# A change to a kernel

A Trainium2 kernel in raw Bass. Each change is traced through the code before it is run; then its result is given, and at the end why.

## The inputs

The reference program's inputs, by name, type and shape:

~~~text
x: float32 [32, 256, 128]
adj: float32 [32, 256, 256]
L0_gnn_w_se: float32 [3, 128]
L0_gnn_b_se: float32 [3]
L0_gnn_conv1_w: float32 [128, 128, 1]
L0_gnn_bn1_g: float32 [128]
L0_gnn_bn1_b: float32 [128]
L0_gnn_bn1_m: float32 [128]
L0_gnn_bn1_v: float32 [128]
L0_gnn_conv2_w: float32 [128, 128, 17]
L0_gnn_bn2_g: float32 [128]
L0_gnn_bn2_b: float32 [128]
L0_gnn_bn2_m: float32 [128]
L0_gnn_bn2_v: float32 [128]
L0_gnn_w_msg: float32 [128, 128]
L0_gnn_b_msg: float32 [128]
L0_gnn_w_ih: float32 [384, 256]
L0_gnn_b_ih: float32 [384]
L0_gnn_w_hh: float32 [384, 128]
L0_gnn_b_hh: float32 [384]
L1_gnn_eps: float32 [1]
L1_gnn_W1: float32 [128, 256]
L1_gnn_b1: float32 [256]
L1_gnn_W2: float32 [256, 128]
L1_gnn_b2: float32 [128]
~~~

## The kernel

This version passes the check below. Parts that the changes do not touch are left out, as marked.

~~~python
import concourse.bass as bass
from concourse import mybir
from contextlib import ExitStack
F32 = mybir.dt.float32
F32R = mybir.dt.float32r
ALU = mybir.AluOpType
ACT = mybir.ActivationFunctionType
BN_EPS = 1e-5
LN_EPS = 1e-5
def build_program(nc, x, adj, w_se, b_se, conv1_w, bn1_g, bn1_b, bn1_m, bn1_v, conv2_w, bn2_g, bn2_b, bn2_m,
                  bn2_v, w_msg, b_msg, w_ih, b_ih, w_hh, b_hh, eps, W1, b1, W2, b2, out):
    B, N, D = x.shape
    HID = W1.shape[1]
    TAPS = conv2_w.shape[2]
    P = 128
    BP = 2
    PAIRS = B // BP
    QUADS = PAIRS // 2
    M = N // 2
    T = BP * N
    TILES = T // P
    PAD = TAPS // 2
    J = N // 4
    JP = J + 5
    HP = 4 * JP
# ... lines 26 to 28 left out
    HALF = 4 * J
    AHEAD = 3
    RING, NAT_RING, T_RING = 4, 3, 5
    SQ = 32
# ... lines 33 to 52 left out
    GATE_R, GATE_Z, GATE_N = range(3)
# ... lines 54 to 57 left out
    BN1, BN2, BIH, BHH, B1 = 0, 4, 8, 11, 14
    VECS = 16
# ... lines 60 to 62 left out
    with ExitStack() as ctx:
        def sb(name, shape, dt=F32):
            return ctx.enter_context(nc.sbuf_tensor(name, shape, dt))
        def sem(name):
            return ctx.enter_context(nc.semaphore(name))
        ps = ctx.enter_context(nc.psum_tensor("ps", [P, 8, 512], F32))
        CV, A1, DA, DB, GR, GNH, GNI, GZ = range(8)
        ident = sb("ident", [P, P])
        conv1_nat = sb("conv1_nat", [P, D])
        late = sb("late", [P, D * TAPS])
# ... lines 73 to 79 left out
        cols = sb("cols", [P, VECS])
# ... lines 81 to 88 left out
        gin2 = sb("gin2", [P, 2, D])
# ... lines 90 to 96 left out
        b_rs = sb("b_rs", [P, 1])
        b_zs = sb("b_zs", [P, 1])
# ... lines 99 to 102 left out
        b2_row = sb("b2_row", [P, D])
        diag = sb("diag", [P, P])
        minus_half = sb("minus_half", [P, 2 * TILES])
        ln_eps = sb("ln_eps", [P, 2 * TILES])
# ... lines 107 to 109 left out
        xT = [sb(f"xT{k}", [P, T]) for k in range(T_RING)]
# ... lines 111 to 114 left out
        last_y2 = g1[:, 0:T].rearrange("c (t f) -> c t f", f=D)
# ... lines 116 to 132 left out
        hidden = sb("hidden", [P, 2, T])
# ... lines 134 to 141 left out
        r_t = sb("r_t", [P, T])
        z_t = sb("z_t", [P, T])
        ghn = sb("ghn", [P, T])
        u = sb("u", [P, T])
        n_t = sb("n_t", [P, T])
        d = sb("d", [P, T])
        yT = sb("yT", [P, T])
        st = sb("st", [P, 2 * TILES, 6])
        mean = sb("mean", [P, 2 * TILES])
        half = sb("half", [P, 2 * TILES])
        sq = sb("sq", [P, 2 * TILES])
        var = sb("var", [P, 2 * TILES])
# ... lines 154 to 159 stand in the diff
        h_hi = sb("h_hi", [P, T], F32R)
        h_lo = sb("h_lo", [P, T], F32R)
        h_plain = v_t[:].rearrange("c v j -> c (v j)")[:, 0:T]
        ident_zero = sem("ident_zero")
        ident_ready = sem("ident_ready")
# ... lines 165 to 200 left out
        out_free = [sem(f"out_free{k}") for k in range(2)]
# ... lines 202 to 211 left out
        r_done = sem("r_done")
        z_done = sem("z_done")
        n_done = sem("n_done")
        y_turned = sem("y_turned")
        agg_done = sem("agg_done")
        hidden0_done = sem("hidden0_done")
        hidden1_done = sem("hidden1_done")
        gin_done = sem("gin_done")
# ... lines 220 to 225 left out
        exp_ready = sem("exp_ready")
# ... lines 227 to 230 left out
        ghn_ready = sem("ghn_ready")
        r_tanh = sem("r_tanh")
        z_tanh = sem("z_tanh")
        n_ready = sem("n_ready")
        x1_ready = sem("x1_ready")
        h_hi_ready = sem("h_hi_ready")
        h_copied = sem("h_copied")
        hidden_ready = sem("hidden_ready")
        out_ready = sem("out_ready")
# ... lines 240 to 253 left out
        u_done = sem("u_done")
        w_ready = sem("w_ready")
        e_ready = sem("e_ready")
        y_ready = sem("y_ready")
        last_d_ready = sem("last_d_ready")
        ln_stats = sem("ln_stats")
        ln_sums = sem("ln_sums")
        ln_terms = sem("ln_terms")
# ... lines 262 to 267 stand in the diff
        lr_built = sem("lr_built")
        d_ready = sem("d_ready")
# ... lines 270 to 275 stand in the diff
        def tile_range(piece):
            return range(2 * piece[0], 2 * (piece[0] + piece[1]))
        def columns_of(piece):
            return slice(N * piece[0], N * (piece[0] + piece[1]))
        def y_bank(n, piece):
            if piece == WHOLE:
                return A1 if n == PAIRS - 1 else GR
            return (GR, CV)[piece[0]]
        def agg_bank(n, piece):
            if piece == WHOLE:
                return GNH if n == PAIRS - 1 else A1
            return (GNI, GZ)[piece[0]]
        def hidden_psum(piece, h):
            if piece == WHOLE:
                return ps[:, DA + h, :]
            return ps[:, ((GNH, GR), (DA, DB))[piece[0]][h], 0:N]
# ... lines 292 to 308 stand in the diff
        assert sum(n for _, _, n in WAVES) == BLOCKS
        def wave_of(block_):
            return 1 + max(n for n, (_, first, _) in enumerate(WAVES) if first <= block_)
        STEPS = 6
        def turn_bank(k):
            return {1: GNH, 2: GR}.get(k, A1)
        POINT_BANK = {minus(0): CV, plus(0): GNI, minus(1): GNH, plus(1): CV, minus(2): GNI, plus(2): CV, INF: GNH}
        def conv1_bank(k):
            if k < AHEAD:
                return GNI if k == 0 else GR
            return CV if k % 2 == 0 else GNI
        def out_tile(i):
            return out_nat[i % 2]
        block = ctx.enter_context(nc.Block())
        @block.sync
        def _(sp):
            def load_x(k):
                if k >= NAT_RING:
                    sp.wait_ge(x_turned, k - NAT_RING + 1)
                sp.dma_start(x_nat[k % NAT_RING][:], x_pairs[k]).then_inc(x_loaded[k % NAT_RING], 16)
            def load_adj(i):
                if i >= 2:
                    sp.wait_ge(adj_turned, i - 1)
                for k in range(P // SQ):
                    for b in range(BP):
                        dst = adj_sq[i % 2][k * SQ:(k + 1) * SQ, b].rearrange("n t (r c) -> n t r c", c=SQ)
                        sp.dma_start(dst, adj_squares[i, k, :, b]).then_inc(adj_loaded[i % 2], 16)
            def store(i):
                sp.wait_ge(out_ready, i + 1)
                sp.dma_start(out_pairs[i], out_tile(i)[:].rearrange("p (b t) d -> p b t d", b=BP))\
                    .then_inc(out_free[i % 2], 16)
            load_x(0)
            sp.dma_start(conv1_nat[:], conv1_w.rearrange("o i k -> o (i k)")).then_inc(conv1_loaded, 16)
            for k, vector in enumerate((bn1_v, bn1_g, bn1_b, bn1_m)):
                sp.dma_start(vecs[BN1 + k:BN1 + k + 1, :], vector.unsqueeze(0)).then_inc(vecs_loaded, 16)
            load_x(1)
            sp.dma_start(msg_nat[:], w_msg).then_inc(msg_loaded, 16)
            sp.dma_start(se_nat[:], w_se).then_inc(msg_loaded, 16)
            load_x(2)
            sp.dma_start(hh_nat[:], w_hh.rearrange("(g o) i -> o g i", g=3)).then_inc(hh_loaded, 16)
            load_adj(0)
            sp.dma_start(ih_nat[:], w_ih.rearrange("(g o) i -> o g i", g=3)).then_inc(ih_loaded, 16)
            sp.dma_start(gin1[:], W1).then_inc(gin_loaded, 16)
            sp.dma_start(gin2[:], W2.rearrange("(h p) d -> p h d", h=2)).then_inc(gin_loaded, 16)
# ... lines 353 to 355 left out
            for i in range(PAIRS):
                if i + AHEAD + NAT_RING < PAIRS:
                    load_x(i + AHEAD + NAT_RING)
                if i + 2 < PAIRS:
                    load_adj(i + 2)
# ... lines 361 to 368 stand in the diff
                sp.wait_ge(out_free[k], 16 * (QUADS + k))
        @block.gpsimd
        def _(pool):
            pool.memset(ident[:], 0.0).then_inc(ident_zero, 1)
# ... lines 373 to 378 left out
            pool.memset(ln_eps[:, LN1_SLOTS], 4 * LN_EPS)
# ... lines 380 to 383 left out
            pool.memset(minus_half[:], -0.5).then_inc(consts_ready, 1)
            for dst, vector in ((bse_row, b_se), (bmsg_row, b_msg), (b2_row, b2), (eps_col, eps)):
                pool.dma_start(dst[:], vector.partition_broadcast(P)).then_inc(rows_loaded, 16)
# ... lines 387 to 392 left out
            pool.tensor_tensor(bn_r[:], bn_t[:], minus_half[:, 0:2], ALU.pow).then_inc(bn_rsqrt, 1)
            pool.wait_ge(bn_ready, 1)
            pool.tensor_tensor(ls[:].rearrange("c p a -> c (p a)"), bn_scale[:, 1:2].to_broadcast([P, 6]),
                               lambdas[:].rearrange("c p a -> c (p a)"), ALU.mult).then_inc(ls_ready, 1)
            def build_lr(k):
                hi, lo = lr[:, :, 0:3], lr[:, :, 6:9]
                if k >= 1:
                    pool.wait_ge(lr_turned, k)
                pool.wait_ge(s_ready, k + 1)
                pool.tensor_tensor(s_sq[:], s_nat[:], s_nat[:], ALU.mult)
                pool.tensor_tensor(lr[:, :, 12:15], s_nat[:], s_nat[:], ALU.mult)
                pool.tensor_copy(hi, s_nat[:]).then_inc(s_hi_ready, 1)
                pool.wait_ge(s_hi_ready, k + 1)
                pool.tensor_tensor(lo, s_nat[:], hi.bitcast(F32), ALU.subtract)
                pool.tensor_tensor(lr[:, :, 15:18], s_sq[:], lr[:, :, 12:15].bitcast(F32),
                                   ALU.subtract).then_inc(s_lo_ready, 1)
                pool.tensor_copy(lr[:, :, 3:6], hi.bitcast(F32))
                for at in (0, 6):
                    pool.tensor_scalar(lr[:, :, S_PAD + at:S_PAD + at + 3], hi.bitcast(F32), -2.0, 0.0,
                                       ALU.mult, ALU.add)
                pool.wait_ge(s_lo_ready, k + 1)
                pool.tensor_tensor(lr[:, :, S_PAD + 18:S_PAD + 24], lr[:, :, 12:18].bitcast(F32),
                                   zeros[:], ALU.add)
                pool.tensor_copy(lr[:, :, 9:12], lo.bitcast(F32))
                for at in (3, 9):
                    ins = pool.tensor_scalar(lr[:, :, S_PAD + at:S_PAD + at + 3], lo.bitcast(F32), -2.0, 0.0,
                                             ALU.mult, ALU.add)
                ins.then_inc(lr_built, 1)
            def scale_shift(n, slots):
                pool.wait_ge(ln_terms, n)
                pool.tensor_tensor(neg_mean[:, slots], mean[:, slots], minus_half[:, slots], ALU.mult)
                pool.wait_ge(ln_var, n)
                pool.tensor_tensor(rstd[:, slots], var[:, slots], minus_half[:, slots], ALU.pow).then_inc(ln_rstd, 1)
# ... lines 426 to 436 stand in the diff
            pool.wait_ge(gin_loaded, 16 * 2)
# ... lines 438 to 461 stand in the diff
            for k, vector in enumerate((bn2_v, bn2_g, bn2_b, bn2_m)):
                act.dma_start(vecs[BN2 + k:BN2 + k + 1, :], vector.unsqueeze(0)).then_inc(vecs_loaded, 16)
            for at, vector in ((BIH, b_ih), (BHH, b_hh), (B1, b1)):
                n = vector.shape[0] // P
                act.dma_start(vecs[at:at + n, :], vector.rearrange("(k c) -> k c", k=n)).then_inc(vecs_loaded, 16)
            def copy_x(k):
                bank = turn_bank(k)
                act.wait_ge(x_turned, k + 1)
                act.activation(x_hi[k % RING][:], ps[:, bank, :], ACT.Copy).then_inc(x_hi_ready, 1)
                act.activation(xT[k % T_RING][:], ps[:, bank, :], ACT.Copy).then_inc(xT_ready, 1)
            def first_conv_out(k):
# ... lines 473 to 476 left out
                src = ps[:, conv1_bank(k), :].rearrange("c (b n) -> c b n", b=BP)
                dst = hs[:, at * HP:(at + BP) * HP].rearrange("c (b n) -> c b n", b=BP)[:, :, PAD:PAD + N]
                act.activation(dst, src, ACT.Relu, bias=bn_shift[:, 0:1], scale=bn_scale[:, 0:1])\
                    .then_inc(h1_ready, 1)
            def shift_x(k):
# ... lines 482 to 484 left out
                act.activation(yc[(k // 2) % 2][:, k % 2, :], xT[k % T_RING][:], ACT.Identity,
                               bias=bn_shift[:, 1:2]).then_inc(xs_ready, 1)
# ... lines 487 to 517 left out
            def conv_first(i):
                act.wait_ge(conv_added, i // 2 + 1)
                if i >= 1:
                    act.wait_ge(z_done, i)
                act.activation(xc_hi[:], yc[(i // 2) % 2][:, i % 2, :], ACT.Relu).then_inc(xc_hi_ready, 1)
            def xn_first(i):
                act.wait_ge(xn_done, i + 1)
                act.activation(xn_hi[:], ps[:, GNI, :], ACT.Copy).then_inc(xn_hi_ready, 1)
            def gate_hidden(i):
                act.wait_ge(xgate_done, i + 1)
                act.activation(ghn[:], ps[:, GNH, :], ACT.Identity, bias=cols[:, BHH + GATE_N:BHH + GATE_N + 1])\
                    .then_inc(ghn_ready, 1)
            def reset_gate(i):
                act.wait_ge(r_done, i + 1)
                act.activation(r_t[:], ps[:, GR, :], ACT.Tanh, bias=b_rs[:], scale=0.5).then_inc(r_tanh, 1)
            def update_gate(i):
# ... lines 534 to 547 stand in the diff
            def agg_first(n):
                act.wait_ge(agg_done, n)
                act.activation(h_hi[:], ps[:, A1, :], ACT.Copy).then_inc(h_hi_ready, 1)
            def agg_copy(n, piece=WHOLE):
# ... lines 552 to 563 stand in the diff
                if i >= 2:
                    act.wait_ge(out_free[i % 2], 16 * (i // 2))
                for t in range(TILES):
                    ins = act.activation(out_tile(i)[:, t, :], y2[:, t, :], ACT.Identity,
                                         bias=shift[:, TILES + t:TILES + t + 1],
                                         scale=rstd[:, TILES + t:TILES + t + 1])
                ins.then_inc(out_ready, 1)
            def copy_wave(n):
                bank, first, blocks = WAVES[n]
# ... lines 573 to 576 left out
            act.activation(conv1_hi[:], ps[:, GZ, 0:P], ACT.Copy).then_inc(conv1_hi_ready, 1)
            copy_x(0)
            act.wait_ge(vecs_turned, 1)
            act.activation(cols[:], ps[:, CV, 0:VECS], ACT.Copy).then_inc(cols_ready, 1)
# ... lines 581 to 587 left out
            act.activation(msgse[:, 0:P + 3], ps[:, GZ, 0:P + 3], ACT.Copy).then_inc(msgse_ready, 1)
# ... lines 589 to 606 left out
            for i in range(PAIRS - 1):
                q, even = i // 2, i % 2 == 0
                ahead = q + 1 if not even and q + 1 < QUADS else None
# ... lines 610 to 660 left out
                reset_gate(i)
                if ahead is not None:
                    v_first(ahead, 2)
                update_gate(i)
                if message(i) is not None:
                    relu_msg(message(i))
            last = PAIRS - 1
            conv_first(last)
            exponential(last)
# ... lines 670 to 694 stand in the diff
                dve.wait_ge(xT_ready, k + 1)
                dve.tensor_tensor(x_lo[k % RING][:], ps[:, turn_bank(k), :], x_hi[k % RING][:].bitcast(F32),
                                  ALU.subtract).then_inc(x_ready, 1)
            def split_wave(n):
                bank, first, blocks = WAVES[n]
                dve.wait_ge(w_hi_ready, n + 1)
                dve.tensor_tensor(w_lo[:, first:first + blocks, :], ps[:, bank, 0:blocks * P],
                                  w_hi[:, first:first + blocks, :].bitcast(F32), ALU.subtract).then_inc(w_split, 1)
            def padded(tile, at, n=2):
                return tile[:, at:at + 4 * VN].rearrange("c (j s) -> c j s", s=4)[:, :, 0:n]
            def v_pair(q, a, step):
# ... lines 706 to 710 left out
                dve.scalar_tensor_tensor(v_t[:, minus(a), :], ev[:, :, 0], -ALPHAS[a], ev[:, :, 1],
                                         ALU.mult, ALU.add).then_inc(v_ready, 1)
            def v_unit_first(q):
# ... lines 714 to 717 left out
                dve.tensor_tensor(ev[:], ev[:], padded(hs, 0), ALU.add).then_inc(v_step, 1)
            def v_differences(q):
                dve.tensor_tensor(g1[:], hs[:, 2:2 + GLEN], hs[:, 0:GLEN], ALU.subtract).then_inc(v_step, 1)
# ... lines 721 to 788 left out
            def turn_adj(i):
                dve.wait_ge(adj_loaded[i % 2], 16 * (P // SQ) * BP * (i // 2 + 1))
                if i < 2:
                    dve.wait_ge(u_ready, 3)
                else:
                    dve.wait_ge(agg_done, i - 1)
                dve.transpose(adjT[i % 2][:].rearrange("c b n -> c (b n)"),
                              adj_sq[i % 2][:].rearrange("c b t n -> c (b t n)")).then_inc(adj_turned, 1)
            def mask(i):
                dve.wait_ge(adj_turned, i + 1)
                dve.wait_ge(exp_ready, i + 1)
                if i >= 1:
                    dve.wait_ge(xn_done, i)
                dve.tensor_tensor(amask[:], adjT[i % 2][:], expd[:], ALU.mult).then_inc(amask_ready, 1)
# ... lines 803 to 813 left out
            def new_gate(i):
                dve.wait_ge(r_tanh, i + 1)
                dve.wait_ge(ghn_ready, i + 1)
                dve.scalar_tensor_tensor(u[:], r_t[:], 1.0, ghn[:], ALU.add, ALU.mult).then_inc(u_done, 1)
                dve.wait_ge(n_done, i + 1)
                dve.wait_ge(u_done, i + 1)
                dve.scalar_tensor_tensor(u[:], u[:], 0.5, ps[:, GNI, :], ALU.mult, ALU.add).then_inc(w_ready, 1)
            def state_out(i):
                dve.wait_ge(z_tanh, i + 1)
                dve.wait_ge(d_ready, i + 1)
                dve.scalar_tensor_tensor(d[:], z_t[:], 1.0, d[:], ALU.add, ALU.mult).then_inc(e_ready, 1)
# ... lines 825 to 834 stand in the diff
                dve.wait_ge(y2_ready, n)
# ... lines 836 to 843 stand in the diff
                dve.tensor_tensor(var[:, slots], st[:, slots, 2], st[:, slots, 5], ALU.add).then_inc(ln_sums, 1)
# ... lines 845 to 851 stand in the diff
                    .then_inc(ln_var, 1)
            def agg_second(n):
                dve.wait_ge(h_hi_ready, n)
                dve.tensor_tensor(h_lo[:], ps[:, A1, :], h_hi[:].bitcast(F32), ALU.subtract).then_inc(h_ready, 1)
            def ln2_residual(n, piece=WHOLE):
                ts = tiles_of(piece)
                dve.wait_ge(gin_done, n)
                dve.wait_ge(x1b_ready, n)
                src = ps[:, out_bank(piece), :].rearrange("c (t f) -> c t f", t=TILES)[:, ts]
                dve.tensor_tensor((y2 if piece == WHOLE else last_y2)[:, ts], src, x1b[:, ts], ALU.add)\
                    .then_inc(y2_ready, 1)
# ... lines 863 to 870 left out
            dve.tensor_tensor(parts_unit[1], taps[:, :, :, 3], taps[:, :, :, 1], ALU.add).then_inc(tap_terms, 1)
# ... lines 872 to 875 left out
            dve.tensor_tensor(u_unit[0], parts_unit[0], parts_unit[1], ALU.subtract).then_inc(u_ready, 1)
# ... lines 877 to 921 left out
            for i in range(PAIRS - 1):
                q, even = i // 2, i % 2 == 0
                ahead = q + 1 if not even and q + 1 < QUADS else None
# ... lines 925 to 966 left out
                else:
# ... lines 968 to 972 left out
                    if ahead is not None:
                        conv_sum(ahead, 0)
                    conv_second(i)
                    if ahead is not None:
                        v_other(ahead, 2)
                new_gate(i)
                if message(i) is not None:
                    message_out(message(i))
                if ahead is not None:
                    v_second(ahead, 2)
                if i >= 1:
# ... lines 984 to 1030 stand in the diff
                pe.matmul(dst, w_hi[:, block_, :], moving_hi, start=start, stop=False)
                pe.matmul(dst, w_hi[:, block_, :], moving_lo, start=False, stop=False)
                return pe.matmul(dst, w_lo[:, block_, :], moving_hi, start=False, stop=stop)
            def gate_product(bank, source, g, moving_hi, moving_lo, start, stop):
                return split_product(ps[:, bank, :], GATE[source] + g, moving_hi[:], moving_lo[:], start, stop)
            def point(q, v):
# ... lines 1037 to 1039 left out
                dst = ps[:, POINT_BANK[v], 0:HALF].rearrange("c (b j) -> c b j", b=4)
# ... lines 1041 to 1044 left out
            def point_minus(q, a):
# ... lines 1046 to 1051 left out
                elif a == 1:
                    if i >= 0:
                        pe.wait_ge(ghn_ready, i + 1)
                    else:
                        pe.wait_ge(rows_ready, 1)
                elif a == 2 and i >= 1:
                    pe.wait_ge(w_ready, i)
                point(q, minus(a)).then_inc(minus_done, 1)
            def point_plus(q, a):
                i = 2 * q + (-1 if a == 0 else 0)
                if q == 0:
                    pe.wait_ge(w_split, wave_of(point_block(plus(a), 3)))
                if a == 0 and i < 0:
                    pe.wait_ge(h1_ready, 1)
                elif a == 0 and i >= 1:
                    pe.wait_ge(w_ready, i)
                elif a == 1:
                    pe.wait_ge(minus_copied, 3 * q + 1)
                    if q >= 1 and 2 * q + 2 < PAIRS:
                        pe.wait_ge(h1_ready, 2 * q + 3)
                elif a == 2:
                    pe.wait_ge(pm_ready, 3 * q + 2)
                point(q, plus(a)).then_inc(plus_done, 1)
# ... lines 1075 to 1080 left out
            def turn_wave(n):
                bank, first, blocks = WAVES[n]
# ... lines 1083 to 1128 left out
            def first_conv(k):
# ... lines 1130 to 1136 left out
                dst, hi, lo = ps[:, conv1_bank(k), :], x_hi[k % RING][:], x_lo[k % RING][:]
# ... lines 1138 to 1202 left out
            def conv_gates(i):
                pe.wait_ge(xc_ready, i + 1)
                for g, bank, done in ((GATE_R, GR, r_done), (GATE_N, GNI, n_done), (GATE_Z, GZ, z_done)):
                    gate_product(bank, FROM_CONV, g, xc_hi, xc_lo, False, True).then_inc(done, 1)
# ... lines 1207 to 1212 left out
            def neighbours(i):
                pe.wait_ge(msg_ready, i + 1)
                pe.wait_ge(amask_ready, i + 1)
                if i % 2 == 0 and head(i) is not None:
# ... lines 1217 to 1219 left out
                batch_products(WHOLE, GNI, msg[i % 2], amask).then_inc(xn_done, 1)
            def turn_y(n, piece=WHOLE):
                bank = y_bank(n, piece)
                pe.wait_ge(y_ready, n)
                for t in tile_range(piece):
# ... lines 1225 to 1231 stand in the diff
                    if head(i + 1) is not None:
                        pe.wait_ge(x_ready, head(i + 1) + 1)
                    elif i >= 1:
                        pe.wait_ge(y2_ready, i)
                batch_products(piece, bank, x1, adjT[i % 2]).then_inc(agg_done, 1)
            def gin_hidden(n, i):
                pe.wait_ge(gin_split, 1)
                pe.wait_ge(h_ready, n)
                pe.wait_ge(exp_ready, i + 1)
                for h, done in ((0, hidden0_done), (1, hidden1_done)):
                    dst, out_cols = hidden_psum(WHOLE, h), slice(h * P, (h + 1) * P)
                    pe.matmul(dst, gin1_hi[:, out_cols], h_hi[:], start=True, stop=False)
                    pe.matmul(dst, gin1_hi[:, out_cols], h_lo[:], start=False, stop=False)
                    pe.matmul(dst, gin1_lo[:, out_cols], h_hi[:], start=False, stop=True).then_inc(done, 1)
            def plain_hidden(n, h, piece=WHOLE):
# ... lines 1247 to 1262 stand in the diff
            pe.wait_ge(conv1_loaded, 16)
            pe.transpose(ps[:, GZ, 0:P], conv1_nat[:], ident[:]).then_inc(conv1_turned, 1)
            turn_x(0)
            pe.wait_ge(vecs_loaded, 16 * 11)
            pe.transpose(ps[:, CV, 0:VECS], vecs[:], ident[0:VECS, 0:VECS]).then_inc(vecs_turned, 1)
# ... lines 1268 to 1276 left out
            pe.transpose(ps[:, GZ, P:P + 3], se_nat[:], ident[0:3, 0:3]).then_inc(msgse_turned, 1)
# ... lines 1278 to 1295 left out
            for i in range(PAIRS - 1):
                q, even = i // 2, i % 2 == 0
                ahead = q + 1 if not even and q + 1 < QUADS else None
                if i >= 1:
                    turn_lr(i)
                if even:
# ... lines 1302 to 1307 stand in the diff
                    pe.wait_ge(h1_ready, 3)
                    turn_wave(6)
                distances(i)
                if head(i) is not None:
                    turn_x(head(i))
                if i == 0:
                    pe.wait_ge(hh_loaded, 16)
                    pe.wait_ge(w_split, 6)
# ... lines 1316 to 1322 stand in the diff
                    first_conv(head(i))
                if i == 0:
                    turn_wave(8)
                    pe.wait_ge(ih_loaded, 16)
                    pe.wait_ge(x_ready, AHEAD + 1)
                    turn_wave(9)
                if even:
                    point_plus(q, 2)
# ... lines 1331 to 1333 left out
                if i == 0:
                    pe.wait_ge(exp_ready, 1)
# ... lines 1336 to 1355 left out
            last = PAIRS - 1
            hi, lo = x_hi[last % RING], x_lo[last % RING]
            distances(last)
            x_gates(last)
            pe.wait_ge(r_tanh, last)
            gate_product(GR, FROM_X, GATE_R, hi, lo, True, False)
            pe.wait_ge(y2_ready, last - 1)
            turn_y(last)
            pe.wait_ge(xc_ready, PAIRS)
            pe.wait_ge(w_ready, last)
            for g, bank in ((GATE_R, GR), (GATE_N, GNI), (GATE_Z, GZ)):
                gate_product(bank, FROM_CONV, g, xc_hi, xc_lo, g == GATE_N, False)
            pe.wait_ge(msg_ready, PAIRS)
# ... lines 1369 to 1386 stand in the diff
                for h in range(2):
                    plain_hidden(PAIRS + k, h, HALVES[k])
            for k in range(BP):
                gin_out(PAIRS + k, HALVES[k])
# ... lines 1391 to 1410 left out
~~~

## The check

Each version is built for the chip and then run in the instruction-level simulator with its race detector on. The run must end, and the outputs must be finite and agree with the reference within bounds. A version can fail by a data race, a semaphore race, a deadlock, NaN or inf, wrong values, a read of memory that it has not written, or a refusal by the build. The simulator fills memory that was never written with NaN and refuses most reads of bytes that still belong to an earlier tile.

## Change 1, to the kernel above

~~~diff
--- before.py
+++ after.py
@@ -154,6 +154,7 @@
         rstd = sb("rstd", [P, 2 * TILES])
         shift = sb("shift", [P, 2 * TILES])
         neg_mean = sb("neg_mean", [P, 2 * TILES])
+        moments = sb("moments", [P, TILES, 2])
         x1 = sb("x1", [P, TILES, D])
         mix_x1 = x1[:].rearrange("c t f -> c (t f)")
         mix = (yT[:, 0:2 * P], u[:, 0:2 * P], mix_x1[:, 0:2 * P], mix_x1[:, 2 * P:4 * P])
@@ -262,6 +263,11 @@
         ln_var = sem("ln_var")
         h_ready = sem("h_ready")
         y2_ready = sem("y2_ready")
+        tail_stats = sem("tail_stats")
+        tail_moments = sem("tail_moments")
+        tail_var = sem("tail_var")
+        tail_x1_ready = sem("tail_x1_ready")
+        tail_hidden_ready = sem("tail_hidden_ready")
         last_out_ready = sem("last_out_ready")
         s_hi_ready = sem("s_hi_ready")
         s_lo_ready = sem("s_lo_ready")
@@ -270,6 +276,7 @@
         ln_rstd = sem("ln_rstd")
         ln_shift = sem("ln_shift")
         x1b_ready = sem("x1b_ready")
+        tail_rstd = sem("tail_rstd")
         WHOLE, HALVES = (0, BP), ((0, 1), (1, 1))
         def tiles_of(piece):
             return slice(2 * piece[0], 2 * (piece[0] + piece[1]))
@@ -292,17 +299,16 @@
         def out_bank(piece):
             return A1 if piece == WHOLE else (GNI, GZ)[piece[0]]
         LN1_SLOTS, LN2_SLOTS, BOTH_SLOTS = slice(0, TILES), slice(TILES, 2 * TILES), slice(0, 2 * TILES)
-        def half_slots(piece):
-            return slice(2 * piece[0], 2 * (piece[0] + piece[1]))
         def head(i):
             return i + AHEAD if i + AHEAD < PAIRS else None
         def message(i):
             return i + 2 if i + 2 < PAIRS else None
         def ln_slots(i):
             return BOTH_SLOTS if i >= 2 else LN1_SLOTS
-        TAIL_LN1 = [PAIRS + k for k in range(BP)]
-        TAIL_LN2_WHOLE = PAIRS + BP
-        TAIL_LN2 = [PAIRS + BP + 1 + k for k in range(BP)]
+        TAIL_LN1_WHOLE = 1
+        TAIL_LN1 = [2 + k for k in range(BP)]
+        TAIL_LN2 = [2 + BP + k for k in range(BP)]
+        TAIL_JOINT_LN2 = PAIRS
         WAVES = [(DA, UNIT, 4), (CV, W16, 1), (DB, UNIT + 4, 4), (A1, DOUBLE, 4), (GZ, DOUBLE + 4, 4),
                  (GZ, HALVED, 4), (GR, HALVED + 4, 4), (GZ, GATE[FROM_X], 3), (GR, INF_TAPS, 4),
                  (A1, GATE[FROM_NMP], 3), (DA, GATE[FROM_CONV], 3)]
@@ -361,8 +367,8 @@
                 if i >= 2:
                     store(i - 2)
             store(PAIRS - 2)
-            for k, ready in enumerate((out_ready, last_out_ready)):
-                sp.wait_ge(ready, (PAIRS, 1)[k])
+            for k in range(BP):
+                sp.wait_ge(last_out_ready, k + 1)
                 sp.dma_start(out_pairs[PAIRS - 1][:, k], out_tile(PAIRS - 1)[:, 2 * k:2 * k + 2, :])\
                     .then_inc(out_free[(PAIRS - 1) % 2], 16)
             for k in range(2):
@@ -426,11 +432,9 @@
                 pool.wait_ge(ln_rstd, n)
                 pool.tensor_tensor(shift[:, slots], neg_mean[:, slots], rstd[:, slots], ALU.mult)\
                     .then_inc(ln_shift, 1)
-            def add_b2(n, piece=WHOLE):
-                ts = tiles_of(piece)
+            def add_b2(n):
                 pool.wait_ge(x1_ready, n)
-                pool.tensor_tensor(x1b[:, ts], x1[:, ts],
-                                   b2_row[:].unsqueeze(1).to_broadcast([P, 2 * piece[1], D]), ALU.add)\
+                pool.tensor_tensor(x1b, x1[:], b2_row[:].unsqueeze(1).to_broadcast([P, TILES, D]), ALU.add)\
                     .then_inc(x1b_ready, 1)
             pool.wait_ge(rows_loaded, 16 * 4)
             build_lr(0)
@@ -438,24 +442,36 @@
             pool.tensor_copy(gin1_hi[:], gin1[:]).then_inc(gin_hi_ready, 1)
             pool.wait_ge(gin_hi_ready, 1)
             pool.tensor_tensor(gin1_lo[:], gin1[:], gin1_hi[:].bitcast(F32), ALU.subtract).then_inc(gin_split, 1)
-            for i in range(PAIRS):
+            for i in range(PAIRS - 1):
                 if i >= 1:
                     scale_shift(i, ln_slots(i))
-                if i + 1 < PAIRS:
-                    build_lr(i + 1)
+                build_lr(i + 1)
                 if i >= 1:
                     add_b2(i)
-                if i + 1 < PAIRS:
-                    pool.wait_ge(n_ready, i + 1)
-                    pool.tensor_tensor(d[:], xT[i % T_RING][:], n_t[:], ALU.subtract).then_inc(d_ready, 1)
-            for k in range(BP):
-                scale_shift(TAIL_LN1[k], tiles_of(HALVES[k]))
+                pool.wait_ge(n_ready, i + 1)
+                pool.tensor_tensor(d[:], xT[i % T_RING][:], n_t[:], ALU.subtract).then_inc(d_ready, 1)
+            def tail_scale(n, piece):
+                ts = tiles_of(piece)
+                pool.wait_ge(tail_var, n)
+                pool.tensor_tensor(rstd[:, ts], moments[:, ts, 1], minus_half[:, ts], ALU.pow).then_inc(tail_rstd, 1)
+            def tail_b2(n, piece):
+                ts = tiles_of(piece)
+                pool.wait_ge(tail_x1_ready, n)
+                pool.tensor_tensor(x1b[:, ts], x1[:, ts],
+                                   b2_row[:].unsqueeze(1).to_broadcast([P, 2 * piece[1], D]), ALU.add)\
+                    .then_inc(x1b_ready, 1)
+            tail_scale(TAIL_LN1_WHOLE, WHOLE)
+            pool.wait_ge(y2_ready, PAIRS - 2)
+            tail_b2(TAIL_LN1_WHOLE, WHOLE)
+            scale_shift(PAIRS - 1, LN2_SLOTS)
+            for k in range(BP):
+                tail_scale(TAIL_LN1[k], HALVES[k])
             pool.wait_ge(y2_ready, PAIRS - 1)
             for k in range(BP):
-                add_b2(PAIRS + k, HALVES[k])
-            scale_shift(TAIL_LN2_WHOLE, LN2_SLOTS)
-            for k in range(BP):
-                scale_shift(TAIL_LN2[k], half_slots(HALVES[k]))
+                tail_b2(TAIL_LN1[k], HALVES[k])
+            scale_shift(TAIL_JOINT_LN2, LN2_SLOTS)
+            for k in range(BP):
+                tail_scale(TAIL_LN2[k], HALVES[k])
         @block.scalar
         def _(act):
             act.dma_start(conv2_nat, conv2_w).then_inc(conv2_loaded, 16)
@@ -534,14 +550,24 @@
                 act.wait_ge(z_done, i + 1)
                 act.activation(z_t[:], ps[:, GZ, :], ACT.Tanh, bias=b_zs[:], scale=-0.5).then_inc(z_tanh, 1)
                 act.wait_ge(w_ready, i + 1)
-                for piece in (WHOLE,) if i + 1 < PAIRS else HALVES:
-                    cs = columns_of(piece)
-                    act.activation(n_t[:, cs], u[:, cs], ACT.Tanh, bias=cols[:, BIH + GATE_N:BIH + GATE_N + 1])\
-                        .then_inc(n_ready, 1)
-            def ln1_apply(n, ln, piece=WHOLE):
-                bank = y_bank(n, piece)
+                act.activation(n_t[:], u[:], ACT.Tanh, bias=cols[:, BIH + GATE_N:BIH + GATE_N + 1]).then_inc(n_ready, 1)
+            def last_reset(k):
+                cs = columns_of(HALVES[k])
+                act.wait_ge(r_done, PAIRS)
+                act.activation(r_t[:, cs], ps[:, GR, cs], ACT.Tanh, bias=b_rs[:], scale=0.5).then_inc(r_tanh, 1)
+            def last_update(k):
+                cs = columns_of(HALVES[k])
+                act.wait_ge(z_done, PAIRS)
+                act.activation(z_t[:, cs], ps[:, GZ, cs], ACT.Tanh, bias=b_zs[:], scale=-0.5).then_inc(z_tanh, 1)
+            def last_new(k):
+                cs = columns_of(HALVES[k])
+                act.wait_ge(w_ready, PAIRS + k)
+                act.activation(n_t[:, cs], u[:, cs], ACT.Tanh, bias=cols[:, BIH + GATE_N:BIH + GATE_N + 1])\
+                    .then_inc(n_ready, 1)
+            def ln1_apply(n, ln):
+                bank = y_bank(n, WHOLE)
                 act.wait_ge(ln_shift, ln)
-                for t in tile_range(piece):
+                for t in range(TILES):
                     ins = act.activation(x1[:, t, :], ps[:, bank, t * P:(t + 1) * P], ACT.Identity,
                                          bias=shift[:, t:t + 1], scale=rstd[:, t:t + 1])
                 ins.then_inc(x1_ready, 1)
@@ -552,12 +578,11 @@
                 cs = columns_of(piece)
                 act.wait_ge(agg_done, n)
                 act.activation(h_plain[:, cs], ps[:, agg_bank(n, piece), cs], ACT.Copy).then_inc(h_copied, 1)
-            def gin_relu(n, piece=WHOLE):
-                cs = columns_of(piece)
+            def gin_relu(n):
                 act.wait_ge(hidden0_done, n)
-                act.activation(hidden[:, 0, cs], hidden_psum(piece, 0), ACT.Relu, bias=cols[:, B1:B1 + 1])
+                act.activation(hidden[:, 0, :], hidden_psum(WHOLE, 0), ACT.Relu, bias=cols[:, B1:B1 + 1])
                 act.wait_ge(hidden1_done, n)
-                act.activation(hidden[:, 1, cs], hidden_psum(piece, 1), ACT.Relu, bias=cols[:, B1 + 1:B1 + 2])\
+                act.activation(hidden[:, 1, :], hidden_psum(WHOLE, 1), ACT.Relu, bias=cols[:, B1 + 1:B1 + 2])\
                     .then_inc(hidden_ready, 1)
             def ln2_apply(i, ln):
                 act.wait_ge(ln_shift, ln)
@@ -670,25 +695,22 @@
             gate_hidden(last)
             act.wait_ge(xn_done, PAIRS)
             act.activation(xn_hi[:], ps[:, CV, :], ACT.Copy).then_inc(xn_hi_ready, 1)
-            ln1_apply(last, last)
-            reset_gate(last)
-            update_gate(last)
             agg_copy(last)
+            for k in range(BP):
+                last_reset(k)
+            for k in range(BP):
+                last_new(k)
+                last_update(k)
+            gin_relu(last)
             ln2_apply(last - 2, last)
-            gin_relu(last)
-            for k in range(BP):
-                ln1_apply(PAIRS + k, TAIL_LN1[k], HALVES[k])
             for k in range(BP):
                 agg_copy(PAIRS + k, HALVES[k])
             for k in range(BP):
-                gin_relu(PAIRS + k, HALVES[k])
-            ln2_apply(PAIRS - 2, TAIL_LN2_WHOLE)
-            act.wait_ge(ln_shift, TAIL_LN2[0])
-            act.wait_ge(out_free[(PAIRS - 1) % 2], 16 * ((PAIRS - 1) // 2))
-            for t in tile_range(HALVES[0]):
-                ins = act.activation(out_tile(PAIRS - 1)[:, t, :], last_y2[:, t, :], ACT.Identity,
-                                     bias=shift[:, t:t + 1], scale=rstd[:, t:t + 1])
-            ins.then_inc(out_ready, 1)
+                cs = columns_of(HALVES[k])
+                act.wait_ge(hidden0_done, PAIRS + k)
+                act.activation(hidden[:, 0, cs], hidden_psum(HALVES[k], 0), ACT.Relu, bias=cols[:, B1:B1 + 1])\
+                    .then_inc(hidden_ready, 1)
+            ln2_apply(PAIRS - 2, TAIL_JOINT_LN2)
         @block.vector
         def _(dve):
             def split_x(k):
@@ -825,10 +847,10 @@
                 dve.wait_ge(e_ready, i + 1)
                 dve.scalar_tensor_tensor(yT[:], xT[i % T_RING][:], 4.0, d[:], ALU.mult, ALU.subtract)\
                     .then_inc(y_ready, 1)
-            def ln1_tiles(n, piece=WHOLE):
-                bank = y_bank(n, piece)
+            def ln1_tiles(n):
+                bank = y_bank(n, WHOLE)
                 dve.wait_ge(y_turned, n)
-                for t in tile_range(piece):
+                for t in range(TILES):
                     ins = dve.bn_stats(st[:, t, :], ps[:, bank, t * P:(t + 1) * P])
                 return ins
             def ln2_tiles(n):
@@ -836,8 +858,7 @@
                 for t in range(TILES):
                     ins = dve.bn_stats(st[:, TILES + t, :], y2[:, t, :])
                 return ins
-            def join_halves(n, slots, ins, eps_slots=None):
-                eps_slots = eps_slots or slots
+            def join_halves(n, slots, ins):
                 ins.then_inc(ln_stats, 1)
                 dve.wait_ge(ln_stats, n)
                 dve.tensor_tensor(half[:, slots], st[:, slots, 1], st[:, slots, 4], ALU.subtract)
@@ -845,7 +866,7 @@
                 dve.tensor_tensor(mean[:, slots], st[:, slots, 1], st[:, slots, 4], ALU.add)
                 dve.wait_ge(ln_sums, n)
                 dve.tensor_tensor(sq[:, slots], half[:, slots], half[:, slots], ALU.mult)
-                dve.scalar_tensor_tensor(var[:, slots], var[:, slots], 1.0 / D, ln_eps[:, eps_slots],
+                dve.scalar_tensor_tensor(var[:, slots], var[:, slots], 1.0 / D, ln_eps[:, slots],
                                          ALU.mult, ALU.add).then_inc(ln_terms, 1)
                 dve.wait_ge(ln_terms, n)
                 dve.scalar_tensor_tensor(var[:, slots], sq[:, slots], 0.25, var[:, slots], ALU.mult, ALU.add)\
@@ -984,47 +1005,82 @@
                     ln2_residual(i)
             last = PAIRS - 1
             conv_second(last)
+            turn_adj(last)
             state_out(last - 1)
-            ln2_tiles(last - 1)
-            ins = ln1_tiles(last)
-            turn_adj(last)
+            def tail_variance(n, piece, tile, eps):
+                ts = tiles_of(piece)
+                for t in tile_range(piece):
+                    ins = dve.bn_stats(st[:, t, :], tile(t))
+                ins.then_inc(tail_stats, 1)
+                dve.wait_ge(tail_stats, n)
+                for t in tile_range(piece):
+                    ins = dve.bn_aggr(moments[:, t, :], st[:, t, :])
+                ins.then_inc(tail_moments, 1)
+                dve.wait_ge(tail_moments, n)
+                dve.tensor_scalar(moments[:, ts, 1], moments[:, ts, 1], eps, None, ALU.add).then_inc(tail_var, 1)
+            def tail_apply(n, piece, dst, src):
+                dve.wait_ge(tail_rstd, n)
+                for t in tile_range(piece):
+                    ins = dve.tensor_scalar(dst[:, t, :], src(t), moments[:, t, 0:1], rstd[:, t:t + 1],
+                                            ALU.subtract, ALU.mult)
+                return ins
+            def y_tiles(n, piece):
+                return lambda t: ps[:, y_bank(n, piece), t * P:(t + 1) * P]
+            dve.wait_ge(y_turned, last)
+            tail_variance(TAIL_LN1_WHOLE, WHOLE, y_tiles(last, WHOLE), 4 * LN_EPS)
             mask(last)
-            join_halves(last, BOTH_SLOTS, ins)
             adj_diagonal(last)
+            dve.wait_ge(agg_done, last - 1)
+            dve.wait_ge(x1b_ready, last - 1)
+            tail_apply(TAIL_LN1_WHOLE, WHOLE, x1, y_tiles(last, WHOLE)).then_inc(tail_x1_ready, 1)
             dve.wait_ge(xn_hi_ready, PAIRS)
             dve.tensor_tensor(xn_lo[:], ps[:, CV, :], xn_hi[:].bitcast(F32), ALU.subtract).then_inc(xn_ready, 1)
-            new_gate(last)
-            for k in range(BP):
-                cs = columns_of(HALVES[k])
-                dve.wait_ge(n_ready, PAIRS + k)
-                dve.wait_ge(z_tanh, PAIRS)
-                last_x = xT[(PAIRS - 1) % T_RING]
+            ins = ln2_tiles(last - 1)
+            join_halves(last, LN2_SLOTS, ins)
+            last_x = xT[last % T_RING]
+            for k in range(BP):
+                n, cs = PAIRS + k, columns_of(HALVES[k])
+                dve.wait_ge(r_tanh, n)
+                dve.wait_ge(ghn_ready, PAIRS)
+                dve.scalar_tensor_tensor(u[:, cs], r_t[:, cs], 1.0, ghn[:, cs], ALU.add, ALU.mult).then_inc(u_done, 1)
+                dve.wait_ge(n_done, PAIRS)
+                dve.wait_ge(u_done, n)
+                dve.scalar_tensor_tensor(u[:, cs], u[:, cs], 0.5, ps[:, GNI, cs], ALU.mult, ALU.add)\
+                    .then_inc(w_ready, 1)
+            for k in range(BP):
+                n, cs = PAIRS + k, columns_of(HALVES[k])
+                dve.wait_ge(n_ready, n)
                 dve.tensor_tensor(d[:, cs], last_x[:, cs], n_t[:, cs], ALU.subtract).then_inc(last_d_ready, 1)
                 dve.wait_ge(last_d_ready, 1 + k)
-                dve.scalar_tensor_tensor(d[:, cs], z_t[:, cs], 1.0, d[:, cs], ALU.add, ALU.mult)\
-                    .then_inc(e_ready, 1)
-                dve.wait_ge(e_ready, PAIRS + k)
+                dve.wait_ge(z_tanh, n)
+                dve.scalar_tensor_tensor(d[:, cs], z_t[:, cs], 1.0, d[:, cs], ALU.add, ALU.mult).then_inc(e_ready, 1)
+                dve.wait_ge(e_ready, n)
                 dve.scalar_tensor_tensor(yT[:, cs], last_x[:, cs], 4.0, d[:, cs], ALU.mult, ALU.subtract)\
                     .then_inc(y_ready, 1)
             for k in range(BP):
-                ins = ln1_tiles(PAIRS + k, HALVES[k])
-                join_halves(TAIL_LN1[k], tiles_of(HALVES[k]), ins)
+                dve.wait_ge(y_turned, PAIRS + k)
+                tail_variance(TAIL_LN1[k], HALVES[k], y_tiles(PAIRS + k, HALVES[k]), 4 * LN_EPS)
+            dve.wait_ge(agg_done, last)
+            dve.wait_ge(x1b_ready, last)
+            for k in range(BP):
+                tail_apply(TAIL_LN1[k], HALVES[k], x1, y_tiles(PAIRS + k, HALVES[k])).then_inc(tail_x1_ready, 1)
+            dve.wait_ge(out_ready, last - 1)
             ln2_residual(last)
             ins = ln2_tiles(last)
-            join_halves(TAIL_LN2_WHOLE, LN2_SLOTS, ins)
+            join_halves(TAIL_JOINT_LN2, LN2_SLOTS, ins)
+            for k in range(BP):
+                cs = columns_of(HALVES[k])
+                dve.wait_ge(hidden1_done, PAIRS + k)
+                dve.tensor_scalar(hidden[:, 1, cs], hidden_psum(HALVES[k], 1), cols[:, B1 + 1:B1 + 2], 0.0,
+                                  ALU.add, ALU.max).then_inc(tail_hidden_ready, 1)
             for k in range(BP):
                 ln2_residual(PAIRS + k, HALVES[k])
                 dve.wait_ge(y2_ready, PAIRS + k)
-                for t in tile_range(HALVES[k]):
-                    ins = dve.bn_stats(st[:, t, :], last_y2[:, t, :])
-                join_halves(TAIL_LN2[k], half_slots(HALVES[k]), ins,
-                            slice(TILES, TILES + 2))
-            dve.wait_ge(ln_shift, TAIL_LN2[1])
+                tail_variance(TAIL_LN2[k], HALVES[k], lambda t: last_y2[:, t, :], LN_EPS)
             dve.wait_ge(out_free[(PAIRS - 1) % 2], 16 * ((PAIRS - 1) // 2))
-            for t in tile_range(HALVES[1]):
-                ins = dve.tensor_scalar(out_tile(PAIRS - 1)[:, t, :], last_y2[:, t, :], rstd[:, t:t + 1],
-                                        shift[:, t:t + 1], ALU.mult, ALU.add)
-            ins.then_inc(last_out_ready, 1)
+            for k in range(BP):
+                tail_apply(TAIL_LN2[k], HALVES[k], out_tile(PAIRS - 1), lambda t: last_y2[:, t, :])\
+                    .then_inc(last_out_ready, 1)
         @block.tensor
         def _(pe):
             def split_product(dst, block_, moving_hi, moving_lo, start, stop):
@@ -1225,7 +1281,10 @@
                     ins = pe.transpose(ps[:, bank, t * P:(t + 1) * P], yT[:, t * P:(t + 1) * P], ident[:])
                 ins.then_inc(y_turned, 1)
             def aggregate(n, i, piece=WHOLE):
-                pe.wait_ge(x1_ready, n)
+                if n < PAIRS - 1:
+                    pe.wait_ge(x1_ready, n)
+                else:
+                    pe.wait_ge(tail_x1_ready, n - PAIRS + 2)
                 pe.wait_ge(adj_diag_ready, i + 1)
                 bank = agg_bank(n, piece)
                 if bank == A1:
@@ -1247,16 +1306,19 @@
                 pe.wait_ge(h_copied, n - PAIRS + 2)
                 pe.matmul(hidden_psum(piece, h), gin1[:, h * P:(h + 1) * P], h_plain[:, columns_of(piece)],
                           start=True, stop=True).then_inc((hidden0_done, hidden1_done)[h], 1)
+            def out_tiles(bank, tiles):
+                for t in tiles:
+                    for h in range(2):
+                        ins = pe.matmul(ps[:, bank, t * P:(t + 1) * P], hidden[:, h, t * P:(t + 1) * P],
+                                        gin2[:, h, :], start=(h == 0), stop=(h == 1))
+                return ins
             def gin_out(n, piece=WHOLE):
-                bank = out_bank(piece)
                 pe.wait_ge(hidden_ready, n)
                 if n < PAIRS - 1:
                     pe.wait_ge(h_ready, n)
-                for t in tile_range(piece):
-                    for h in range(2):
-                        ins = pe.matmul(ps[:, bank, t * P:(t + 1) * P], hidden[:, h, t * P:(t + 1) * P],
-                                        gin2[:, h, :], start=(h == 0), stop=(h == 1))
-                ins.then_inc(gin_done, 1)
+                if piece != WHOLE:
+                    pe.wait_ge(tail_hidden_ready, n - PAIRS + 1)
+                out_tiles(out_bank(piece), tile_range(piece)).then_inc(gin_done, 1)
             pe.wait_ge(ident_ready, 1)
             for _ in range(28):
                 pe.transpose(ps[:, GNI, 0:P], ident[:], ident[:])
@@ -1302,6 +1364,8 @@
                     point_plus(q, 1)
                 elif ahead is not None:
                     point_minus(ahead, 0)
+                if i == 1:
+                    point_plus(ahead, 0)
                 if i >= 1:
                     turn_y(i)
                 if i == 0:
@@ -1316,7 +1380,7 @@
                     turn_wave(7)
                 if even:
                     point_minus(q, 2)
-                elif ahead is not None:
+                elif ahead is not None and i > 1:
                     point_plus(ahead, 0)
                 x_gates(i)
                 if head(i) is not None:
@@ -1369,18 +1433,19 @@
             pe.wait_ge(amask_ready, PAIRS)
             pe.wait_ge(pm_ready, 3 * QUADS)
             batch_products(WHOLE, CV, msg[last % 2], amask).then_inc(xn_done, 1)
+            pe.wait_ge(ghn_ready, PAIRS)
+            aggregate(last, last - 1)
             pe.wait_ge(xn_ready, PAIRS)
             for g, bank, done in ((GATE_R, GR, r_done), (GATE_N, GNI, n_done), (GATE_Z, GZ, z_done)):
                 gate_product(bank, FROM_NMP, g, xn_hi, xn_lo, False, True).then_inc(done, 1)
-            pe.wait_ge(ghn_ready, PAIRS)
-            aggregate(last, last - 1)
+            pe.wait_ge(exp_ready, PAIRS)
+            for h in range(2):
+                plain_hidden(last, h)
             turn_y(PAIRS, HALVES[0])
-            pe.wait_ge(exp_ready, PAIRS)
-            plain_hidden(last, 0)
+            pe.wait_ge(hidden_ready, last)
+            out_tiles(out_bank(WHOLE), tile_range(HALVES[0]))
             turn_y(PAIRS + 1, HALVES[1])
-            plain_hidden(last, 1)
-            pe.wait_ge(x1_ready, last)
-            gin_out(last)
+            out_tiles(out_bank(WHOLE), tile_range(HALVES[1])).then_inc(gin_done, 1)
             for k in range(BP):
                 aggregate(PAIRS + k, last, HALVES[k])
             for k in range(BP):
~~~

### Trace

1. The diff, hunk by hunk.
- Adds `moments` [P, TILES, 2], 32 bytes a partition.
- Adds semaphores `tail_stats`, `tail_moments`, `tail_var`, `tail_x1_ready`, `tail_hidden_ready`, `tail_rstd`.
- Replaces the tail constants: TAIL_LN1_WHOLE=1, TAIL_LN1=[2,3], TAIL_LN2=[4,5], TAIL_JOINT_LN2=PAIRS.
- SP waits on `last_out_ready` 1 and 2 for the last two stores.
- Pool: loop to PAIRS-1, then `tail_scale`, `tail_b2`, `scale_shift`.
- ACT: halves for reset, update and new gates; no ln1_apply in the tail; hidden plane 0 only for the halves.
- DVE: bn_aggr variances, applies, plane 1 of hidden, final output.
- PE: `aggregate` waits on `tail_x1_ready`, `plain_hidden(last, h)` moved, `out_tiles`, and `point_plus(ahead, 0)` moved earlier when i is 1.

2. Counts, with L = PAIRS-1. `ln_stats`, `ln_sums`, `ln_terms`, `ln_var` are incremented once per `join_halves`. The loop joins serve n = 1..L-1; the tail calls n = L, then n = PAIRS. `scale_shift(L)` and `scale_shift(PAIRS)` match them. `ln_shift` reaches L, then PAIRS; `ln2_apply(L-2, L)` and `ln2_apply(L-1, PAIRS)` match. `tail_var` reaches 1..5 in the order 1, 2, 3, 4, 5, and Pool issues tail_scale 1, 2, 3, 4, 5. `tail_x1_ready` reaches 1, 2, 3; `aggregate(last)` waits L-PAIRS+2 = 1, and PAIRS+k waits 2+k. These agree.

3. `x1b_ready`: Pool's loop gives L-1, `tail_b2(1, WHOLE)` gives L, the halves L+1 and L+2. `ln2_residual(last)` waits L and `ln2_residual(PAIRS+k)` waits PAIRS+k = L+1+k. `tail_b2(1)` overwrites x1b after `y2_ready` L-1, which is `PAIRS - 2`, so the residual of L-1 has read it. The halves wait for `y2_ready` L, the residual of `last`.

4. x1 written on DVE by `tail_apply(1)`: old readers are aggregate(L-1), waited by `agg_done` last-1, and add_b2(L-1), waited by `x1b_ready` L-1. The halves wait `agg_done` L and `x1b_ready` L. Each earlier reader has its own wait. `mix_x1` is only an alias for startup use; its readers lie in omitted lines.

5. Do same-engine reads have waits? tail_variance: bn_stats writes st[0..3], the last increments `tail_stats`; the wait then precedes bn_aggr. Only the last of each run increments; the passing `ln1_tiles` relies on the same completion of a strict FIFO queue. bn_aggr writes moments; wait `tail_moments`; the scalar add reads moments[:, ts, 1] and rewrites it; Pool waits `tail_var`. tail_apply reads `moments[:, t, 0:1]`, written by bn_aggr and waited through `tail_moments`, and rstd after `tail_rstd`. bn_aggr receives one [P, 6] entry, two triples from bn_stats: mean and variance over D=128. In `join_halves`, `var` is (st2+st5)/D + 0.25·(st1-st4)² + `ln_eps` and mean is st1+st4, multiplied by -0.5: st1 and st4 are means and st2, st5 are counts times variances, so, `ln_eps` apart, the aggregate is the same quantity.

6. Epsilon: join_halves gets 0.25·diff² + (sum)/D + ln_eps, a true variance. LN1 uses 4*LN_EPS, since yT is twice the state; the new code passes 4*LN_EPS for y and LN_EPS for last_y2. `tensor_scalar(..., eps, None, ALU.add)` has one operation. The pow uses `minus_half`, as `scale_shift` does. tail_apply gives (y - mean)·rstd, which equals rstd·y - mean·rstd. Values hold.

7. st and moments reuse across pieces: tail_variance(2) writes moments[0:2], while tail_apply(1) read them earlier on DVE. For TAIL_LN2[0], moments[0:2] is rewritten after tail_apply(2). Pool's tail_scale(2) read moments[0:2] before `tail_rstd` 2, which DVE awaited. rstd[0:2] rewritten by tail_scale(2): readers are tail_apply(1) on DVE, which precedes the `tail_var` 2 increment in FIFO order. The first tail_scale(1) overwrites rstd[0:4] last read by `ln1_apply(L-1)` on ACT. Is ln1_apply(L-1) ordered before tail_var 1? DVE waits `y_turned` L before tail_variance; PE's turn_y(last) waits `y2_ready` L-1... numerically `last - 1`, whose residual L-1... `y2_ready` value L-1 is ln2_residual(L-1), which waits gin_done and thus x1 from ACT. Also Pool's own add_b2(L-1) waited x1_ready L-1. Closed.

8. `mean` and `var` in LN2 slots: scale_shift(PAIRS, LN2) after scale_shift(L, LN2). DVE rewrites mean[LN2] in the second join while Pool may still read it from the first. DVE waits `out_ready, last - 1` before `ln2_residual(last)`. `out_ready` counts one per ln2_apply: index L-2 gives L-1. That apply waited ln_shift L, so Pool has finished. It also guards y2, which ACT reads. Closed; rstd and shift LN2 are likewise ordered by it. The later half slots use moments and rstd[0:4], disjoint.

9. Correction to the pool order: can it deadlock? Pool: tail_b2(1) needs tail_x1_ready 1 and y2_ready L-1; scale_shift(L) needs DVE's join, placed after tail_apply(1), which needs tail_rstd 1. Free. In the join, DVE needs ln2_tiles: y2_ready L-1. DVE's `xn_hi_ready` wait precedes it; xn_hi needs xn_done, from PE after mask. PE then waits `ghn_ready` PAIRS and tail_x1_ready 1, `adj_diag_ready` PAIRS-1 (i = L-1, i+1 = L). DVE gives tail_x1 without PE's aggregate(last). Fine.

10. ACT order: gate_hidden, xn_hi, agg_copy(last) waits agg_done L, then last_reset, which needs r_done. PE runs aggregate before the NMP gates, and `xn_ready` comes from DVE. gin_relu(last) comes after last_new, which needs w_ready PAIRS+k, given by DVE after join L. turn_y(PAIRS) on PE waits y_ready PAIRS, given after n_ready and z_tanh. ACT: last_new(0), last_update(0), last_new(1), last_update(1): no PE dependence on gin. plain_hidden(last) runs before turn_y. Good; `hidden_ready` L is given by gin_relu.

11. Banks. WHOLE aggregate goes to GNH: GNH held ghn input, read after `ghn_ready` PAIRS. y of `last` is in A1; out_bank WHOLE is also A1. out_tiles overwrites A1 after `hidden_ready` L. The A1 reader is now DVE's tail_apply(1), and PE awaited `tail_x1_ready` 1. plain_hidden(last) writes DA and DB; `exp_ready` PAIRS covers the distance reads there. turn_y(PAIRS) goes to GR: the GR reader is ACT's last_reset for both halves; y_ready PAIRS needs DVE's new gates for both halves, including r_tanh PAIRS+1. turn_y(PAIRS+1) goes to CV: the xn reader DVE is done through xn_ready.

12. Half aggregates to GNI and GZ: GNI's reader, DVE's second gate, both halves before y_ready PAIRS. GZ's readers are last_update(0), (1). aggregate(PAIRS+1) waits tail_x1_ready 3, after y_turned PAIRS+1, after y_ready PAIRS+1, after z_tanh PAIRS+1. Closed. Half hidden 0 goes to GNH and GR: GNH was read by agg_copy(last), done; GR by tail_apply(2), waited by tail_x1 2. GR's piece uses columns 0:N=256. Piece 1 uses DA and DB: gin_relu(last) read these before hidden_ready L. gin_out halves go to GNI and GZ: read by agg_copy halves, `h_copied` 2 and 3; hidden_ready follows on ACT in FIFO order.

13. `hidden` reuse: ACT plane 0 write for half k waits hidden0_done PAIRS+k, issued by PE after out_tiles of last. PE matmuls complete in order, so the reads are done. DVE plane 1 write waits hidden1_done PAIRS+k. gin_out waits hidden_ready PAIRS+k and `tail_hidden_ready` k+1: n-PAIRS+1 = 1+k. hidden_ready total: L, then L+1, L+2. Good. h_plain half writes wait agg_done PAIRS+k, which follows plain_hidden(last) on PE.

14. PSUM conflicts: DVE reads and ACT reads of the same bank at once. DVE plane 1 reads GR (half 0) while ACT plane 0 reads GNH. Half 1: DB against DA. ACT last_reset(1) reads GR while DVE new gate 0 reads GNI. tail_apply halves read GR and CV; ACT agg_copy halves read GNI and GZ. PE writes: aggregate(PAIRS) into GNI while turn results are in GR and CV. PE out_tiles(A1) beside DVE's tail_variance of GR. agg_copy(PAIRS) on GNI against DVE's ln2_residual(last) on A1: distinct.

15. r_tanh and z_tanh values: PAIRS and PAIRS+1, with DVE waiting n. `r_t[:, cs]` overwritten by last_reset: earlier reader new_gate(L-1) precedes w_ready L, awaited by ACT in update. z_t's earlier reader is state_out(L-1), which moved after turn_adj; y turned L requires it before the last gates. d, yT: yT rewriting waits for turn_y(L)'s reads; DVE awaited y_turned L. n_t: Pool d(L-1) via d_ready. turn_adj(last) waits `agg_done` L-2, independent of state_out, and PE's aggregate(L-1) for agg_done L-1 precedes in the loop or tail lines left out.

16. Last stores: out_tile(L) written by DVE after `out_free` 16*(L//2); for L odd, buffer 1 was stored (L-1)/2 times. SP issues store(PAIRS-2) first, on the other buffer. Final out_free wait 16*(QUADS+k) stays the same.

17. The moved `point_plus(ahead, 0)` at i=1. ahead=1, q=1: i inside = 2*1-1 = 1, so it waits `w_ready` 1 and writes plus(0), bank GNI. It now precedes turn_y(1). Does turn_y(1) feed w_ready 1? w_ready 1 is pair 0's, already needed for y_ready 1. GNI between: point_minus(ahead, 0) uses CV. Is the V input plus(0) of quad 1 available? Its wait is the `v_split` wait of point_minus(ahead, 0), in omitted lines 1046 to 1051; it comes from DVE in the body of i=0 at a place not printed. If DVE's v_unit_last(1) followed something dependent on turn_y(1), a cycle could form. GNI's old reader new_gate(0) is covered by w_ready 1. Distances(1) is after both in either order, and its place against ACT/DVE cannot be seen. Minus/plus copies on ACT and DVE keep their own order; `minus_copied` comes from lines left out. No cycle appears in the printed lines.

18. Operand legality: bn_aggr on SBUF, tensor_scalar with [P,1] fp32 pointers and one PSUM input, Pool only touches SBUF. `moments[:, ts, 1]` is a stride-2 view, legal. `tail_apply(..., x1, ...)` indexes dst[:, t, :] on the tensor, as x1 does elsewhere.

19. Forecast: every tail count and bank traced closes. The riskiest access is the A1 overwrite by `out_tiles`, closed by `tail_x1_ready` in `aggregate`. The residual risk is the moved `point_plus` at i=1, whose neighbours are not printed. A pass is expected.

Verdict before the run: it passes the check (chance of passing: 77 in 100).

### Result

The version passed the check. It also gave the right result on a Trainium2 chip.

## Why change 1 passed

A near version failed with a data race:

~~~text
RaceCondition: Single-core race (core 0)
WRITE(late) without proper synchronization with prior op READ(late) which is Activation instruction #459, but this WRITE is only synchronized with Activation instructions through #458.
Prior Instruction I-1676 : ACT Activation wait:S[out_free1]>=96 out=[dt.float32@late_set+1536:[[2176, 128], [1, 128]]] in=[dt.float32@late_set+512:[[2176, 128], [1, 128]], dt.float32@shift_set+4:[[8, 128], [1, 1]], dt.float32@rstd_set+4:[[8, 128], [1, 1]], 0] func=ActivationFunctionType.Identity 
[cut]
~~~

From that version to this one:

~~~diff
--- before.py
+++ after.py
@@ -1065,4 +1065,5 @@
             for k in range(BP):
                 tail_apply(TAIL_LN1[k], HALVES[k], x1, y_tiles(PAIRS + k, HALVES[k])).then_inc(tail_x1_ready, 1)
+            dve.wait_ge(out_ready, last - 1)
             ln2_residual(last)
             ins = ln2_tiles(last)
~~~

`ln2_residual(last)` overwrites `y2`, which ACT reads in `ln2_apply(last - 2, last)`. ACT used to issue `ln2_apply(last - 2, last)` before `gin_relu(last)`, so `hidden_ready`, then PE's `gin_done`, covered that read. The change issues `gin_relu(last)` first. Now `dve.wait_ge(gin_done, n)` proves ACT only through `gin_relu(last)`, and `x1b_ready` comes from Pool without that apply behind it.

The added `dve.wait_ge(out_ready, last - 1)` closes this. `out_ready` rises once per `ln2_apply`, so indices 0 to `last - 2` give `last - 1`, posted by the final tile's activation.

The near version lacks only that line. Its message fits: I-1676 is an Identity activation reading `late` and the slot-4 entries of `shift` and `rstd`, which is tile 0 of an LN2 apply. Its wait `S[out_free1]>=96` gives i = 13, equal to `last - 2` if PAIRS is 16. The unordered read is ACT #459, while the write is ordered only through #458, likely the second relu of `gin_relu(last)`. The writer is not named; likely it is the residual add. The deciding rule comes from the code and the message: a wait covers ACT only up to the instruction that posted the count.

The trace in hindsight. The forecast was right. Step 8 decided it: it counted `out_ready` to L-1 and noted "It also guards y2, which ACT reads".
Step 15 is false: "turn_adj(last) waits `agg_done` L-2". The code waits `dve.wait_ge(agg_done, i - 1)` with i = L, so L-1.
Step 17 is false: "Distances(1) is after both in either order". Before the change `point_plus(ahead, 0)` stood after `distances(i)`; only the new version puts it first for i = 1.
Step 19 ranked the A1 overwrite riskiest; the near run points to `y2`.
Step 17's possible cycle, step 15's placement of `aggregate(L-1)` and step 4's startup use of `mix_x1` rested on left-out lines. The pass settles these doubts for the simulator, and the chip's right result agrees.

To carry over. When a consumer is moved ahead of an older read on the same engine queue, check each buffer whose reuse was ordered only through that consumer's semaphore. The later write then needs a wait that proves, directly or through other engines, a count posted by the old read itself or by a compute instruction or an explicit drain after it on that engine.
